# A change to a kernel

A Trainium2 kernel in raw Bass. Each change is traced through the code before it is run; then its result is given, and at the end why.

## The inputs

From the reference program:

~~~python
kernel_name = 'mk_seq_preln_d4_jaxref_r8_04e8bd'
~~~

The reference program's inputs, by name, type and shape:

~~~text
L0_attn_x: float32 [16, 256, 128]
L0_attn_Wq: float32 [128, 1024]
L0_attn_Wk: float32 [128, 1024]
L0_attn_Wv: float32 [128, 1024]
L0_attn_Wo: float32 [1024, 128]
L0_attn_W_feat: float32 [64, 128]
L0_ffn_W1: float32 [512, 128]
L0_ffn_W2: float32 [128, 512]
L0_ffn_ln_g: float32 [128]
L0_ffn_ln_b: float32 [128]
L0_ffn_router_W: float32 [64, 128]
L0_ffn_router_b: float32 [64]
L0_ffn_raw_U: float32 [64, 128]
L0_ffn_raw_V: float32 [64, 128]
L0_ffn_gamma: float32 [1, 1, 128]
L1_attn_w_q: float32 [128, 1024]
L1_attn_w_kv: float32 [128, 2048]
L1_attn_w_out: float32 [1024, 128]
L1_attn_b_out: float32 [128]
L1_attn_scale: float32 [1, 16, 1, 1]
L1_ffn_kernel: float32 [128, 128]
L1_ffn_bias: float32 [128]
L1_ffn_a: float32 [128, 16]
L1_ffn_b: float32 [16, 128]
L2_attn_Win: float32 [128, 512]
L2_attn_bin: float32 [512]
L2_attn_Wx: float32 [256, 40]
L2_attn_bx: float32 [40]
L2_attn_Wdt: float32 [8, 256]
L2_attn_bdt: float32 [256]
L2_attn_A_log: float32 [256, 16]
L2_attn_Dp: float32 [256]
L2_attn_Wout: float32 [256, 128]
L2_attn_bout: float32 [128]
L2_ffn_Wg: float32 [128, 8]
L2_ffn_bg: float32 [8]
L2_ffn_W1: float32 [8, 128, 512]
L2_ffn_b1: float32 [8, 512]
L2_ffn_W2: float32 [8, 512, 128]
L2_ffn_b2: float32 [8, 128]
L2_ffn_gamma: float32 [128]
L2_ffn_beta: float32 [128]
L3_attn_Wq: float32 [128, 128]
L3_attn_Wk: float32 [128, 128]
L3_attn_Wv: float32 [128, 128]
L3_attn_Wo: float32 [128, 128]
L3_attn_delta: float32 [128]
L3_attn_G1: float32 [128, 64]
L3_attn_G2: float32 [64, 128]
L3_attn_norm_w: float32 [128]
L3_ffn_Wqkv: float32 [6, 128, 3072]
L3_ffn_q_scale: float32 [6, 64]
L3_ffn_k_scale: float32 [6, 64]
L3_ffn_Wo: float32 [6, 1024, 128]
L3_ffn_ln_g: float32 [6, 128]
L3_ffn_ln_b: float32 [6, 128]
L3_ffn_W1: float32 [6, 128, 682]
L3_ffn_b1: float32 [6, 682]
L3_ffn_W2: float32 [6, 341, 128]
L3_ffn_b2: float32 [6, 128]
~~~

## The kernel

This version passes the check below. Parts that the changes do not touch are left out, as marked.

~~~python
from contextlib import ExitStack
import numpy as np
import concourse.bass as bass
from concourse import mybir
ALU = mybir.AluOpType
ACT = mybir.ActivationFunctionType
AX_X = mybir.AxisListType.X
F32 = mybir.dt.float32
U32 = mybir.dt.uint32
BF16 = mybir.dt.bfloat16
P = 128
BATCH, SEQ, D = 16, 256, 128
TILES = BATCH * SEQ // P
GT = 4
GN = GT * P
GROUPS = TILES // GT
GB = GN // SEQ
# ... lines 18 to 23 left out
DEPTH, WINDOW = 6, 32
# ... lines 25 to 30 left out
def restart(nc, sems):
    numbers = sorted(s.num for s in sems)
# ... lines 33 to 36 left out
def spread(a, n):
    return a.unsqueeze(-1).broadcast_to([*a.shape, n])
# ... lines 39 to 55 left out
class LayerNorm:
    def __init__(self, nc, ctx, consts, bank, name, room=None):
        sb = lambda n, s: ctx.enter_context(nc.sbuf_tensor(n.replace("ln", name, 1), s, F32))
        self.ident, self.bank = consts["ident"], bank
        self.stats, self.moments = sb("ln_stats_t", [P, GT, 6]), sb("ln_moments_t", [P, GT, 2])
        self.var, self.log, self.rstd = sb("ln_var_t", [P, GT]), sb("ln_log_t", [P, GT]), sb("ln_rstd_t", [P, GT])
        self.xn, self.xnT = room or (sb("ln_xn", [P, GT, D]), sb("ln_xnT", [P, GN]))
        self.sems = signals(nc, ctx, "ln_stats ln_moments ln_var ln_log ln_rstd ln_normed ln_turned ln_ready".replace("ln_", name + "_"))
        (self.stats_done, self.moments_done, self.var_done, self.log_done, self.rstd_done, self.normed,
         self.turned, self.ready) = self.sems
    def vector(self, dve, x):
        self.gather_moments(dve, x)
        self.normalize(dve, x)
# ... lines 69 to 76 left out
    def normalize(self, dve, x):
        dve.wait_ge(self.rstd_done, 1)
        for t in range(GT):
            dve.tensor_scalar(self.xn[:, t, :], x[:, t, :], self.moments[:, t, 0:1], self.rstd[:, t:t + 1],
                              ALU.subtract, ALU.mult).then_inc(self.normed, 1)
# ... lines 82 to 97 left out
def favor_attention(nc, x, banks, consts, w):
    EPS = 1e-6 * NF
    QK_BANK, FEATURE_BANK, S_BANK, V_BANK, X_BANK = 0, 2, 4, 6, 7
    with ExitStack() as ctx:
        sb = lambda n, s: ctx.enter_context(nc.sbuf_tensor("favor_" + n, s, F32))
        ln = LayerNorm(nc, ctx, consts, banks[:, X_BANK, :], "favor_ln")
        xnT_of, v1_of = sb("xnT", [P, 2, GN]), sb("v1", [P, 2, GT, H, HD + 1])
        qs, ks = sb("qs", [P, 2, GN]), sb("ks", [P, 2, GN])
        qf, kf = sb("qf", [P, 2, GN]), sb("kf", [P, 2, GN])
        scores = sb("scores", [P, 2, GB, CAUSAL])
        den, rden = sb("den", [P, 2, GT]), sb("rden", [P, 2, GT])
        y, yT = sb("y", [P, 2, GT, D]), sb("yT", [P, PAIRS, GN])
        sems = signals(nc, ctx, "projected squared copied featured exped scored masked summed den_ready "
                                "rden_ready head_done v_projected v_copied y_turned y_copied out_ready added")
        (projected, squared, copied, featured, exped, scored, masked, summed, den_ready, rden_ready, head_done,
         v_projected, v_copied, y_turned, y_copied, out_ready, added) = sems
        sems = ln.sems + sems
# ... lines 115 to 125 left out
        def step(heads_of, make_of, parity):
# ... lines 127 to 130 left out
            schedule = Schedule({
                "moments": (A, 0, 1), "root": (A, 1, 1), "norm": (A, 2, 1), "turn_x": (A, 3, 1), "copy_x": (A, 4, 1),
                "project_v": (A * 2 * GT, 6, 2), "copy_v": (A * 2 * GT, 7, 2),
                "project": (B * PAIRS, 0, 2), "rows": (B * H, 1, 1), "features": (B * H, 2, 1), "exp": (B * H, 3, 1),
                "score": (B * H, 4, 1), "mask": (B * H, 5, 1), "values": (B * H, 6, 1), "normalize": (B * H, 7, 1),
                "turn_y": (B * PAIRS, 9, 2), "copy_y": (B * PAIRS, 10, 2)})
            with nc.Block() as block:
                @block.tensor
                def _(pe):
# ... lines 140 to 163 left out
                    def score(h):
                        pe.wait_ge(exped, 2 * h + 2)
                        for b in range(GB):
                            if h:
                                pe.wait_ge(masked, GB * (h - 1) + b + 1)
                            c = b * SEQ
                            pe.matmul(banks[:, S_BANK + b, 0:SEQ], kf[:, h % 2, c:c + P], qf[:, h % 2, c:c + SEQ],
                                      start=True, stop=True)
                            pe.matmul(banks[:, S_BANK + b, SEQ:CAUSAL], kf[:, h % 2, c + P:c + SEQ],
                                      qf[:, h % 2, c + P:c + SEQ], start=True, stop=True).then_inc(scored, 1)
# ... lines 174 to 194 left out
                    for i in range(schedule.steps):
                        schedule.run("turn_x", i, lambda _: ln.tensor(pe))
                        schedule.run("values", i, values)
                        schedule.run("score", i, score)
# ... lines 199 to 202 left out
                    if B:
# ... lines 204 to 208 left out
                        last.then_inc(out_ready, 1)
                @block.scalar
                def _(act):
# ... lines 212 to 214 left out
                    def copy_v(n):
                        act.wait_ge(v_projected, n + 1)
                        act.copy(v1_new[:, n // 2, (n % 2) * PAIRS:(n % 2 + 1) * PAIRS, 0:HD],
                                 banks[:, X_BANK, :].rearrange("p (h d) -> p h d", d=HD)).then_inc(v_copied, 1)
                    def square(h):
                        r = h % 2
                        for n, s in enumerate((qs, ks)):
                            act.wait_ge(projected, h // 2 * 2 + n + 1)
                            if h >= 2:
                                act.wait_ge(featured, 2 * (h - 2) + n + 1)
                            act.activation(s[HD:P, h % 2, :], banks[r * HD:(r + 1) * HD, QK_BANK + n, :], ACT.Square)\
                                .then_inc(squared, 1)
# ... lines 227 to 235 left out
                    for i in range(schedule.steps):
                        schedule.run("root", i, lambda _: ln.root(act))
                        schedule.run("copy_x", i, copy_x)
                        schedule.run("copy_v", i, copy_v)
                        schedule.run("copy_y", i, copy_y)
                        schedule.run("exp", i, exp)
                        schedule.run("rows", i, square)
                @block.vector
                def _(dve):
# ... lines 245 to 259 left out
                    def normalize(h):
                        dve.wait_ge(summed, h + 1)
                        out = banks[:, V_BANK, 0:GT * (HD + 1)].rearrange("p (t e) -> p t e", e=HD + 1)
                        dve.tensor_scalar(den[:, h % 2, :], out[:, :, HD], EPS, None, ALU.add).then_inc(den_ready, 1)
                        dve.wait_ge(den_ready, h + 1)
                        dve.reciprocal(rden[:, h % 2, :], den[:, h % 2, :]).then_inc(rden_ready, 1)
                        dve.wait_ge(rden_ready, h + 1)
                        if h >= 4:
                            dve.wait_ge(y_turned, h // 2 - 1)
                        dve.tensor_tensor(y[:, h // 2 % 2, :, h % 2 * HD:(h % 2 + 1) * HD], out[:, :, 0:HD],
                                          spread(rden[:, h % 2, :], HD), ALU.mult).then_inc(head_done, 1)
                    for i in range(schedule.steps):
                        schedule.run("moments", i, lambda _: ln.gather_moments(dve, xa))
                        schedule.run("norm", i, lambda _: ln.normalize(dve, xa))
                        schedule.run("normalize", i, normalize)
                        schedule.run("mask", i, mask)
                        schedule.run("rows", i, copy)
                    if B:
                        dve.wait_ge(out_ready, 1)
                        dve.tensor_tensor(xb, xb, banks[:, QK_BANK, :].rearrange("p (t d) -> p t d", d=D), ALU.add)\
                            .then_inc(added, 1)
            restart(nc, sems)
        pipeline(nc, step)
def router_ffn(nc, x, banks, consts, w):
    SIDE = 2
    DFF, NB, TOP, TAU, EPS = 512, 64, 8, 10.0, 1e-6
    CH = DFF // P
    with ExitStack() as ctx:
# ... lines 288 to 293 left out
        hT_of = sb("hT", [P, SIDE, CH, GN])
        r_of, alpha_of, left_of, phi_of, picked_of = (sb(n, [P, SIDE, GT, NB]) for n in ("r", "alpha", "left", "phi", "picked"))
        top_of, pickedT_of = sb("top", [P, SIDE, GT, TOP]), sb("pickedT", [NB, SIDE, GN])
        total_of, tanh_of, rtotal_of, coef_of = (sb(n, [P, SIDE, GT]) for n in ("total", "tanh", "rtotal", "coef"))
        steps, turned, read = signals(nc, ctx, "unit_steps unit_turned unit_read")
        sems = signals(nc, ctx, "widened gelu_done logits clipped exped alpha_ready top_ready left_ready phi_ready "
                                "total_ready tanh_ready eps_added coef_part coef_ready latent picked_part picked_ready "
                                "picked_turned picked_copied out_ready added")
        (widened, gelu_done, logits, clipped, exped, alpha_ready, top_ready, left_ready, phi_ready, total_ready,
         tanh_ready, eps_added, coef_part, coef_ready, latent, picked_part, picked_ready, picked_turned,
         picked_copied, out_ready, added) = sems
        sems = [s for ln in lns + lns2 for s in ln.sems] + [steps, turned, read] + sems
# ... lines 306 to 336 left out
        restart(nc, sems)
        with nc.Fori(0, GROUPS // SIDE) as turn:
# ... lines 339 to 341 left out
            with nc.Block() as block:
                @block.tensor
                def _(pe):
# ... lines 345 to 376 left out
                    for u in range(SIDE):
# ... lines 378 to 384 left out
                        last.then_inc(out_ready, 1)
# ... lines 386 to 414 left out
                def _(dve):
                    for u, ln in enumerate(lns):
                        ln.gather_moments(dve, group(u))
                    for u, ln in enumerate(lns):
                        ln.normalize(dve, group(u))
# ... lines 420 to 422 left out
                    for ln, ln2 in zip(lns, lns2):
                        ln2.normalize(dve, ln.xn)
# ... lines 425 to 453 left out
                    for u in range(SIDE):
                        dve.wait_ge(out_ready, u + 1)
                        dve.tensor_tensor(group(u), group(u), banks[:, R_BANK(u), :].rearrange("p (t d) -> p t d", d=D), ALU.add)\
                            .then_inc(added, 1)
            restart(nc, sems)
def cosine_attention(nc, x, banks, consts, w):
    HALF = INNER // 2
    UP = 2.0 ** 32
    N = GROUPS * PAIRS
# ... lines 463 to 466 left out
    within = lambda n: n if 0 <= n < N else None
# ... lines 468 to 473 left out
    with ExitStack() as ctx:
# ... lines 475 to 478 left out
        xn, xnT = sb("xn", [P, GT, D]), sb("xnT", [P, 2, GN])
        qk, sq = sb("qk", [P, 3, 2, GN]), sb("sq", [P, 2, GN])
        ss, inv, inv_all = sb("ss", [P, 2, SEQ]), sb("inv", [P, 2, SEQ]), sb("inv_all", [P, 2, 2, GN])
        v = sb("v", [P, 2, GT, INNER])
        probs, summed = sb("probs", [P, 2, GB, 2, ST, SEQ]), sb("summed", [P, 2, GB, 2, SEQ])
        rden, oT = sb("rden", [P, GN]), sb("oT", [P, OUTS, GN])
# ... lines 485 to 487 left out
        sems = (qk_projected, copied, squared, norm_summed, clamped, logged, inverted, unit, v_projected, v_copied, scored, exped,
                probs_summed, valued, den_logged, rden_ready, normalized, out_ready, added) = signals(
            nc, ctx, "qk_projected copied squared norm_summed clamped logged inverted unit v_projected v_copied scored exped "
            "probs_summed valued den_logged rden_ready normalized out_ready added")
# ... lines 492 to 494 left out
        with nc.Block() as block:
            @block.sync
            def _(sp):
# ... lines 498 to 505 left out
                for i in range(FIRST, LAST + 1):
                    if (n := within(i - 1)) is not None:
                        send_inverse(n)
            @block.tensor
            def _(pe):
# ... lines 511 to 547 left out
                def score(n, s):
                    pe.wait_ge(unit, 2 * n + 2)
                    if n:
                        pe.wait_ge(exped, 4 * (n - 1) + 2 * s + 2)
                    q, k = (qk[:, n % 3, m, :] for m in range(2))
                    for tile in range(ST):
                        at = s * SEQ + tile * P
                        for r in range(2):
                            rows_r = slice(r * HD, (r + 1) * HD)
                            last = pe.matmul(banks[:, S_BANK + 2 * s + r, tile * SEQ:(tile + 1) * SEQ], k[rows_r, at:at + P],
                                             q[rows_r, of_seq(s)], start=True, stop=True)
                    last.then_inc(scored, 1)
# ... lines 560 to 576 left out
                def project_out(tile):
                    g, t = tile // GT, tile % GT
                    pe.wait_ge(normalized, PAIRS * (g + 1))
                    take_x(added, tile + 1)
                    o = banks[:, X_BANK, 0:P]
                    for j in range(PAIRS):
                        pe.matmul(o, oT[:, (PAIRS * g + j) % OUTS, t * P:(t + 1) * P], w["Wo"][:, j, :], start=(j == 0), stop=False)
                    pe.matmul(o, consts["ones"][0:1, 0:P], w["bo"][:], start=False, stop=True).then_inc(out_ready, 1)
# ... lines 585 to 600 stand in the diff
                    if (g := group_at(i, 2 - PAIRS)) is not None:
                        turn_x(g)
                    if (tile := tile_at(i)) is not None:
                        project_out(tile)
            @block.scalar
            def _(act):
                def root(g):
                    act.wait_ge(var_done, g + 1)
# ... lines 609 to 617 left out
                def square(n, m):
                    act.wait_ge(copied, 2 * n + m + 1)
                    if n:
                        act.wait_ge(norm_summed, n)
                    act.activation(sq[:, m, :], qk[:, n % 3, m, :], ACT.Square).then_inc(squared, 1)
                def invert_norm(n):
                    act.wait_ge(clamped, n + 1)
                    act.activation(ss[:, n % 2, :], ss[:, n % 2, :], ACT.Ln).then_inc(logged, 1)
                    act.wait_ge(logged, n + 1)
                    if n >= 2:
                        act.wait_ge(inv_sent[n % 2], 64 * (n // 2))
                    if n == 0:
                        act.wait_ge(up_ready, 1)
                    act.activation(inv[:, n % 2, :], ss[:, n % 2, :], ACT.Exp, bias=up[:], scale=-0.5).then_inc(inverted, 1)
                def copy_v(n):
                    g, t, half = group_of(n), pair_of(n) % GT, pair_of(n) // GT
                    act.wait_ge(v_projected, n + 1)
                    if g >= 2:
                        act.wait_ge(valued, 2 * PAIRS * (g - 1))
                    act.copy(v[:, g % 2, t, half * HALF:(half + 1) * HALF], banks[:, A_BANK, :]).then_inc(v_copied, 1)
# ... lines 638 to 649 left out
                    if n:
                        act.wait_ge(normalized, n)
                    act.activation(rden[:], banks[:, DEN_BANK, :], ACT.Ln).then_inc(den_logged, 1)
                    act.wait_ge(den_logged, n + 1)
                    act.activation(rden[:], rden[:], ACT.Exp, scale=-1.0).then_inc(rden_ready, 1)
                act.preload_act_table_set(EXP_LN)
                act.wait_ge(w["loaded"], w["total"])
                act.activation(peak[:], w["scale"][:], ACT.Exp).then_inc(peak_ready, 1)
# ... lines 658 to 675 stand in the diff
                        copy_x(g)
            @block.vector
            def _(dve):
                def measure(g):
                    for t in range(GT):
                        dve.bn_stats(stats[:, t, :], tiles(g)[:, t, :]).then_inc(stats_done, 1)
                    for t in range(GT):
                        dve.wait_ge(stats_done, GT * g + t + 1)
# ... lines 684 to 711 left out
                def normalize(n):
                    dve.wait_ge(rden_ready, n + 1)
                    if n >= OUTS:
                        dve.wait_ge(out_ready, GT * (group_of(n - OUTS) + 1))
                    dve.tensor_tensor(oT[:, n % OUTS, :], banks[:, O_BANK, :], rden[:], ALU.mult).then_inc(normalized, 1)
                def add_out(tile):
                    dve.wait_ge(out_ready, tile + 1)
                    dve.tensor_tensor(x[:, tile, :], x[:, tile, :], banks[:, X_BANK, 0:P], ALU.add).then_inc(added, 1)
                dve.memset(up[:], 16.0 * float(np.log(2.0))).then_inc(up_ready, 1)
                dve.wait_ge(peak_ready, 1)
                dve.tensor_scalar(npeak[:], peak[:], -1.0, None, ALU.mult).then_inc(npeak_ready, 1)
                for i in range(FIRST, LAST + 1):
                    if (g := group_at(i, -PAIRS)) is not None:
# ... lines 725 to 734 stand in the diff
                        take(i, 1)
                    if (n := within(i - 1)) is not None:
                        unite(n)
                    if (tile := tile_at(i)) is not None:
                        add_out(tile)
            @block.gpsimd
            def _(pool):
                def sum_probs(n, s):
# ... lines 743 to 750 left out
        restart(nc, [*first, *norms, *sems, *inv_sent])
def int4_linear(nc, x, banks, consts, w):
    SIDE = 4
    RANK, QMAX = 16, 7.0
    ROUND = 1.5 * 2.0 ** 23
    with ExitStack() as ctx:
# ... lines 757 to 759 left out
        wq, low = sb("wq", [P, D]), sb("low", [RANK, SIDE, GN])
        quant, quant_max = signals(nc, ctx, "quant_steps quant_max")
        sems = signals(nc, ctx, "low_ready low_copied out_ready added")
        low_ready, low_copied, out_ready, added = sems
        sems = [s for ln in lns for s in ln.sems] + [quant, quant_max] + sems
# ... lines 765 to 793 left out
        restart(nc, sems)
        with nc.Fori(0, GROUPS // SIDE) as turn:
            mine = x[:, bass.ds(turn * SIDE * GT, SIDE * GT), :]
            group = lambda u: mine[:, u * GT:(u + 1) * GT, :]
            with nc.Block() as block:
                @block.tensor
                def _(pe):
# ... lines 801 to 805 left out
                    for u, ln in enumerate(lns):
# ... lines 807 to 812 left out
                        last.then_inc(out_ready, 1)
# ... lines 814 to 823 left out
                def _(dve):
                    for u, ln in enumerate(lns):
                        ln.gather_moments(dve, group(u))
                        if u:
                            lns[u - 1].normalize(dve, group(u - 1))
                    lns[-1].normalize(dve, group(SIDE - 1))
                    for u in range(SIDE):
                        dve.wait_ge(out_ready, u + 1)
                        dve.tensor_tensor(group(u), group(u), banks[:, SIDE + u, :].rearrange("p (t d) -> p t d", d=D), ALU.add)\
                            .then_inc(added, 1)
            restart(nc, sems)
def state_space(nc, x, banks, consts, w):
    INNER_D, NS, RANK = 256, 16, 8
    SPLIT = 3 * 32
    CH = INNER_D // P
    with ExitStack() as ctx:
        sb = lambda n, s, d=F32: ctx.enter_context(nc.sbuf_tensor("mamba_" + n, s, d))
        ln = LayerNorm(nc, ctx, consts, banks[:, 0, :], "mamba_ln")
        a_neg = sb("a_neg", [P, CH, NS])
        xs_of, gate_of, delta_of, dx_of = (sb(n, [P, 2, CH, GN]) for n in ("xs", "gate", "delta", "dx"))
        whole = sb("b_and_c", [SPLIT, 2, GN])
        parts_of = sb("parts", [SPLIT, 2, 2, GN], BF16)
        pick = sb("pick", [SPLIT, NS * P], BF16)
        v = sb("dt_in", [P, CH, GN])
        dp = ln.xn[0:RANK].rearrange("p t d -> p (t d)")
        decay, drive, state = (sb(n, [P, 2, CH, GN]) for n in ("decay", "drive", "state"))
        seen = sb("seen", [P, 3, CH, GN])
        c_wide = sb("c_wide", [P, 2, GN])
        rows = drive[0:SPLIT].rearrange("p a c n -> p (a c n)")
# ... lines 853 to 862 stand in the diff
            def _(sp):
                sp.wait_ge(w["loaded"], w["total"])
                sp.dma_start(rows, w["pick"]).then_inc(pick_loaded, 16)
                sp.wait_ge(pick_loaded, 16)
        with nc.Block() as block:
            @block.scalar
            def _(act):
                act.preload_act_table_set(EXP_LN)
# ... lines 871 to 880 left out
        restart(nc, sems)
        MEASURE, NORMALIZE, TURN, TURNED, WIDEN, SILU, LOWER, BIAS, LOWER_C, BIAS_C, LAST_DT, SPLIT_ALL, SOFTPLUS, DELTA = \
            0, 1, 2, 3, 4, 4, 6, 7, 8, 9, 10, 11, 12, 13
        def step(scan_of, make_of, parity):
# ... lines 885 to 892 left out
            with nc.Block() as block:
                @block.tensor
                def _(pe):
# ... lines 896 to 904 left out
                    def make(n):
# ... lines 906 to 917 left out
                            lower(0)
                            lower(1)
                        if n == LOWER_C:
                            pe.wait_ge(dp_biased, 1)
                            lower(2)
                            pe.wait_ge(whole_ready, 1)
                            dt(0)
                        if n == LAST_DT:
                            pe.wait_ge(whole_ready, 2)
# ... lines 927 to 932 stand in the diff
                        last.then_inc(gathered, 1)
                    for n in range(NS):
                        if S:
                            row = pick[:, n * P:(n + 1) * P]
                            if n >= 2:
                                pe.wait_ge(driven, n - 1)
# ... lines 939 to 944 stand in the diff
                        if A:
                            make(n)
                    if S:
                        gather(NS - 2)
                        gather(NS - 1)
                        if A:
                            pe.wait_ge(dt_biased, CH)
                        pe.wait_ge(gated, CH)
# ... lines 953 to 957 left out
                        last.then_inc(out_ready, 1)
                @block.scalar
                def _(act):
# ... lines 961 to 979 left out
                    for n in range(NS):
                        if S:
                            if n >= 2:
                                act.wait_ge(scanned, CH * (n - 1))
                            for c in range(CH):
                                into = decay[:, n % 2, c, :].rearrange("p (b s) -> p b s", s=SEQ)[:, :, 1:]
                                act.activation(into, delta[:, c, :].rearrange("p (b s) -> p b s", s=SEQ)[:, :, 1:], ACT.Exp,
                                               scale=a_neg[:, c, n:n + 1]).then_inc(decayed, 1)
                            act.wait_ge(c_spread, n + 1)
                            if n >= 2:
                                act.wait_ge(read_out, n - 1)
                            act.copy(c_wide[:, n % 2, :], banks[:, 4 + n % 2, :]).then_inc(c_copied, 1)
                        if A:
                            make(n)
                @block.gpsimd
                def _(pool):
                    for n in range(NS if S else 0):
                        pool.wait_ge(scanned, CH * (n + 1))
# ... lines 998 to 1005 stand in the diff
                    def bias_whole(n):
                        dve.wait_ge(lowered, n + 2)
                        dve.tensor_scalar(whole[:, n, :], banks[0:SPLIT, 1 - n, :], w["bbc"][:, n:n + 1], None, ALU.add)\
                            .then_inc(whole_ready, 1)
                    def bias_dt(c):
                        dve.wait_ge(dt_ready, c + 1)
                        dve.tensor_scalar(v[:, c, :], banks[:, 1 - c, :], w["bdt"][:, c:c + 1], None, ALU.add).then_inc(dt_biased, 1)
                    def make(n):
                        if n == MEASURE:
                            ln.gather_moments(dve, xa)
                        if n == NORMALIZE:
                            ln.normalize(dve, xa)
# ... lines 1018 to 1030 left out
                            for m, (lo, hi) in enumerate(((32, 64), (64, SPLIT))):
                                dve.wait_ge(rest, m + 1)
                                dve.tensor_copy(parts_new[lo:hi], whole[lo:hi]).then_inc(middle_part, 1)
                            dve.wait_ge(middle_part, 2)
                            dve.tensor_tensor(parts_new[64:SPLIT], whole[64:SPLIT], parts_new[64:SPLIT], ALU.subtract)\
                                .then_inc(low_part, 1)
                        if n == DELTA:
                            dve.wait_ge(mag_log, 1)
                            dve.scalar_tensor_tensor(delta_new, v[:], 0.0, mag[:], ALU.max, ALU.add).then_inc(delta_ready, 1)
# ... lines 1040 to 1045 stand in the diff
                                dve.wait_ge(scanned, CH * (n - 1))
                            dve.wait_ge(b_spread, n + 1)
# ... lines 1048 to 1064 stand in the diff
                                                     ALU.mult, ALU.add).then_inc(skip_added, 1)
                            dve.wait_ge(skip_added, c + 1)
                            dve.tensor_tensor(yT[:, c, :], yT[:, c, :], gate[:, c, :], ALU.mult).then_inc(gated, 1)
                        dve.wait_ge(out_ready, 1)
                        dve.tensor_tensor(xg, xg, banks[:, 0, :].rearrange("p (t d) -> p t d", d=D), ALU.add)\
                            .then_inc(added, 1)
            restart(nc, sems)
        pipeline(nc, step)
def expert_ffn(nc, x, banks, consts, w):
    E, TOP, DFF, EPS = 8, 2, 512, 1e-8
    CH = DFF // P
    WIDE_BANKS = (0, 1, 3)
    with ExitStack() as ctx:
# ... lines 1078 to 1080 left out
        hT = sb("hT", [P, 2, CH, GN])
# ... lines 1082 to 1084 left out
        part, weightT = sb("part", [P, TOP, GT, E]), sb("weightT", [E, GN])
        xnT_of, weight_of, acc_of = sb("xnT", [P, 2, GN]), sb("weight", [P, 2, GT, E]), sb("acc", [P, 2, GT, D])
        sums = sb("sums", [P, GT, D])
        sems = signals(nc, ctx, "logits peak_ready centred exped mass_ready rmass_ready prob_ready top_ready placed "
                                "place_copied pair_sum pair_eps rpair_ready share_ready parted weighted w_turned "
                                "w_copied bias_ready acc_ready widened gelu_done narrowed taken scaled_out shifted added")
        (logits, peak_ready, centred, exped, mass_ready, rmass_ready, prob_ready, top_ready, placed, place_copied,
         pair_sum, pair_eps, rpair_ready, share_ready, parted, weighted, w_turned, w_copied, bias_ready, acc_ready,
         widened, gelu_done, narrowed, taken, scaled_out, shifted, added) = sems
        sems = ln.sems + ln2.sems + sems
# ... lines 1095 to 1099 left out
        def step(finish_of, work_of, make_of, parity):
# ... lines 1101 to 1105 left out
            with nc.Block() as block:
# ... lines 1107 to 1175 left out
                def _(dve):
# ... lines 1177 to 1184 left out
                    def finish():
                        ln2.normalize(dve, acc_other)
                        dve.wait_ge(ln2.normed, GT)
                        dve.tensor_tensor(sums[:], ln2.xn[:], w["gamma"][:].unsqueeze(1).broadcast_to([P, GT, D]), ALU.mult)\
                            .then_inc(scaled_out, 1)
                        dve.wait_ge(scaled_out, 1)
                        dve.tensor_tensor(sums[:], sums[:], w["beta"][:].unsqueeze(1).broadcast_to([P, GT, D]), ALU.add)\
                            .then_inc(shifted, 1)
                        dve.wait_ge(shifted, 1)
                        dve.tensor_tensor(xf, xf, sums[:], ALU.add).then_inc(added, 1)
# ... lines 1195 to 1234 left out
                    for e in range(E):
                        if F and e == NORMS:
                            finish()
                        if A and e == NORMS:
                            ln.normalize(dve, xa)
# ... lines 1240 to 1251 left out
            restart(nc, sems)
# ... lines 1253 to 1260 left out
def gated_recurrence(nc, x, banks, consts, w):
    HEADS, HW, CHUNK, EPS = 2, 64, 64, 1e-5
    NC = GN // CHUNK
    SC = NC // GB
    with ExitStack() as ctx:
# ... lines 1266 to 1268 left out
        q_of, k_of, eG_of = (sb(n, [P, 2, GN]) for n in ("q", "k", "eG"))
        sgate_of, vals_of = sb("sgate", [CHUNK, 2, NC, D]), sb("vals", [CHUNK, 2, NC, D])
        z, mag, logf, G, enG = (sb(n, [P, GN]) for n in ("z", "mag", "logf", "G", "enG"))
        low, keys = sb("low", [HW, GN]), sb("keys", [CHUNK, NC, D])
        att = sb("att", [CHUNK, HEADS, NC, CHUNK])
        kv, S = sb("kv", [P, NC, D]), sb("S", [P, NC, D])
        o, osq, ms, lms, rms = sb("o", [CHUNK, NC, D]), sb("osq", [CHUNK, NC, D]), sb("ms", [CHUNK, NC * HEADS]), sb("lms", [CHUNK, NC * HEADS]), sb("rms", [CHUNK, NC * HEADS])
        oT = sb("oT", [P, GN])
        prep = signals(nc, ctx, "prep")[0]
        sems = signals(nc, ctx, "projected q_silu k_sigmoid z_biased low_copied v_ready v_copied gates gate_ready "
# ... lines 1279 to 1281 left out
                                "out_ready added")
        (projected, q_silu, k_sigmoid, z_biased, low_copied, v_ready, v_copied, gates, gate_ready, mag_ready, mag_exp,
         mag_log, logf_ready, G_ready, eG_ready, enG_ready, q_ready, k_ready, keys_turned, keys_copied, att_ready,
         att_masked, kv_ready, kv_scaled, S_ready, o_ready, o_gated, o_squared, ms_ready, ms_eps, ms_log, rms_ready,
         o_normed, o_turned, oT_ready, out_ready, added) = sems
        sems = ln.sems + [prep] + sems
        ch = lambda c: slice(c * CHUNK, (c + 1) * CHUNK)
        at = lambda first, c: banks[0:CHUNK, first + c // 4, (c % 4) * D:(c % 4 + 1) * D]
        both = lambda first: banks[0:CHUNK, first:first + 2, :].rearrange("p a (c d) -> p (a c) d", d=D)
# ... lines 1291 to 1298 left out
        def step(work_on, make_of, parity):
# ... lines 1300 to 1307 left out
            with nc.Block() as block:
                @block.tensor
                def _(pe):
# ... lines 1311 to 1356 left out
                    def way_out():
# ... lines 1358 to 1365 left out
                        last.then_inc(out_ready, 1)
# ... lines 1367 to 1416 left out
                def _(dve):
                    def mask():
                        dve.wait_ge(att_ready, 1)
                        for h in range(HEADS):
                            dve.tensor_tensor(att[:, h, :, :], banks[0:CHUNK, ATT + h, :].rearrange("p (c t) -> p c t", t=CHUNK),
                                              consts["causal"][0:CHUNK, 0:CHUNK].unsqueeze(1).broadcast_to([CHUNK, NC, CHUNK]),
# ... lines 1423 to 1454 left out
                    def decayed():
# ... lines 1456 to 1483 left out
                    if A:
                        decayed()
                    if B:
                        dve.wait_ge(out_ready, 1)
                        dve.tensor_tensor(xb, xb, banks[:, END, :].rearrange("p (t d) -> p t d", d=D), ALU.add)\
                            .then_inc(added, 1)
            restart(nc, sems)
# ... lines 1491 to 1496 left out
def local_layers(nc, x, banks, consts, t, out):
    f = "L3_ffn_"
    SCALE, UP = 8.0, 2.0 ** 32
    CH = len(MLP_CHUNKS)
    FULL, REST = sum(m == P for _, m in MLP_CHUNKS), MLP_CHUNKS[-1][1]
    N, MLPS = DEPTH * STEPS, DEPTH * GROUPS
# ... lines 1503 to 1505 left out
    within = lambda e: e if 0 <= e < 2 * N else None
# ... lines 1507 to 1510 left out
    with ExitStack() as ctx:
# ... lines 1512 to 1522 left out
        sin, sq, ssum = sb("sin", [P, 2, 2, GN]), sb("sq", [P, 2, GN]), sb("ssum", [P, 2, 2, GN])
        rot, inv_all = sb("rot", [P, ROTATED, 2, GN]), sb("inv_all", [P, 2, 2, GN])
        ss, inv = sb("ss", [P, 2, SEQ]), sb("inv", [P, 2, SEQ])
        probs, v = sb("probs", [P, 3, 4, SCORES]), sb("v", [P, 2, GT, INNER])
        rden, oT = sb("rden", [P, 2, SEQ]), sb("oT", [P, QUADS + 1, 2, GN])
        yc, msq = sb("mlp_yc", [P, GN]), sb("mlp_sq", [P, GN])
        z, gate = sb("mlp_z", [P, GN]), sb("gate", [P, CH, GN])
# ... lines 1530 to 1535 left out
        attention = (tabled, qk_projected, v_projected, cosined, sined, rotated, squared, square_summed, norm_summed, clamped, logged, inverted,
                     united, scored, masked, exped, v_copied, valued, den_logged, rden_ready, normalized, wo_done, added) = signals(
            nc, ctx, "tabled qk_projected v_projected cosined sined rotated squared square_summed norm_summed clamped logged inverted united "
            "scored masked exped v_copied valued den_logged rden_ready normalized wo_done added")
        inv_sent = signals(nc, ctx, "inv_sent_even inv_sent_odd")
        mlp = (centering, centered, mlp_squared, var_summed, var_logged, rstd_done, scaled, z_ready, gated, gate_taken, gelu_done, widened, hidden,
               mlp_out, joined, out_turned, out_added) = signals(
            nc, ctx, "centering centered mlp_squared var_summed var_logged rstd_done scaled z_ready gated gate_taken gelu_done widened hidden "
# ... lines 1544 to 1552 left out
        twice = lambda a: a.unsqueeze(1).broadcast_to([P, 2, SEQ])
# ... lines 1554 to 1633 left out
        with nc.Block() as block:
            @block.tensor
            def _(pe):
# ... lines 1637 to 1673 left out
                def score(e):
                    n, s = e // 2, e % 2
                    pe.wait_ge(united, 2 * e + 2)
                    if e:
                        pe.wait_ge(masked, 2 * e)
                    q, k = (rot[:, (2 * n + m) % ROTATED] for m in range(2))
                    for lo, hi, tile in ((0, BAND, 0), (BAND, SCORES, 1)):
                        at = s * SEQ + tile * P
                        for half in range(2):
                            for r in range(4):
                                rows_r = slice(32 * r, 32 * r + 32)
                                last = pe.matmul(banks[:, S_BANK + r, lo:hi], k[rows_r, half, at:at + P], q[rows_r, half, at:at + hi - lo],
                                                 start=(half == 0), stop=(half == 1))
                    last.then_inc(scored, 1)
# ... lines 1688 to 1710 left out
                def project_out(G, part):
                    if part == 0:
                        pe.wait_ge(normalized, 8 * G + 8)
                        take_x(added, 2 * G + 2)
# ... lines 1715 to 1721 left out
                def center_mlp(G):
                    take_x(centered, G + 1)
                    pe.wait_ge(added, 2 * G + 2)
# ... lines 1725 to 1732 left out
                def make_gate(G, c):
# ... lines 1734 to 1738 left out
                    wide(c, MLP, gated)
# ... lines 1740 to 1758 left out
                for i in range(LAST + 1):
# ... lines 1760 to 1764 left out
                    if (e := within(2 * (i - 2))) is not None:
                        score(e)
                    if i < N:
                        project(4 * i + 1)
                    if (e := within(2 * (i - 3) + 1)) is not None:
# ... lines 1770 to 1781 left out
                    if (e := within(2 * (i - 2) + 1)) is not None:
                        score(e)
# ... lines 1784 to 1793 left out
                    if (e := within(2 * (i - 2))) is not None:
# ... lines 1795 to 1804 left out
            def _(act):
# ... lines 1806 to 1812 left out
                def square(c):
                    act.wait_ge(sined, c + 1)
                    if c >= 2 and c % 2 == 0:
                        act.wait_ge(square_summed, c // 2)
                    act.activation(sq[:, c % 2, :], banks[:, QK_BANK, :], ACT.Square).then_inc(squared, 1)
                def invert_norm(n):
                    act.wait_ge(clamped, n + 1)
                    act.activation(ss[:, n % 2, :], ss[:, n % 2, :], ACT.Ln).then_inc(logged, 1)
                    act.wait_ge(logged, n + 1)
                    if n >= 2:
                        act.wait_ge(inv_sent[n % 2], 64 * (n // 2))
                    act.activation(inv[:, n % 2, :], ss[:, n % 2, :], ACT.Exp, bias=up_half[:], scale=-0.5).then_inc(inverted, 1)
                def copy_v(j):
                    G, quad = j // 2 // QUADS, quad_of(j // 2)
                    tile, half = quad % 2 * 2 + j % 2, quad // 2
                    act.wait_ge(v_projected, j + 1)
                    if G >= 2:
                        act.wait_ge(valued, 8 * (G - 1))
                    act.copy(v[:, G % 2, tile, half * INNER // 2:(half + 1) * INNER // 2], banks[:, V_BANK, :]).then_inc(v_copied, 1)
# ... lines 1832 to 1848 left out
                def take_gate(G, c):
                    m, layer = MLP_CHUNKS[c][1], G // GROUPS
                    act.wait_ge(gated, CH * G + c + 1)
# ... lines 1852 to 1860 left out
                for i in range(LAST + 1):
                    if i < N:
                        copy_v(2 * i)
                        square(4 * i)
                    if 1 <= i <= N:
                        invert_norm(i - 1)
                    if (e := within(2 * (i - 2))) is not None:
                        exp(e)
                    if i < N:
                        square(4 * i + 1)
                    if (e := within(2 * (i - 3) + 1)) is not None:
# ... lines 1872 to 1877 left out
                    if i < N:
                        copy_v(2 * i + 1)
                        square(4 * i + 2)
                    if (e := within(2 * (i - 2) + 1)) is not None:
# ... lines 1882 to 1886 left out
                    if i < N:
                        square(4 * i + 3)
                    if (e := within(2 * (i - 2))) is not None:
# ... lines 1890 to 1895 left out
            def _(dve):
# ... lines 1897 to 1923 left out
                def mask(e):
# ... lines 1925 to 1927 left out
                    for r in (0, 2):
                        dve.tensor_tensor(probs[:, e % 3, r:r + 2, :], banks[:, S_BANK + r:S_BANK + r + 2, 0:SCORES],
                                          consts["band"].unsqueeze(1).broadcast_to([P, 2, SCORES]), ALU.add).then_inc(masked, 1)
                def normalize(e):
                    n, s = e // 2, e % 2
                    dve.wait_ge(rden_ready, e + 1)
                    if n > QUADS and s == 0:
                        dve.wait_ge(wo_done, (n - QUADS - 1) // QUADS + 1)
                    dve.tensor_tensor(oT[:, n % (QUADS + 1), :, of_seq(s)], halves(banks[:, O_BANK, :]), twice(rden[:, e % 2, :]), ALU.mult)\
                        .then_inc(normalized, 1)
                def add_out(G):
                    dve.wait_ge(wo_done, G + 1)
                    for side, a in y_sides(G % GROUPS):
                        dve.tensor_tensor(a, a, seqs(banks[side, X_BANK, :]), ALU.add).then_inc(added, 1)
# ... lines 1942 to 1962 left out
                for i in range(LAST + 1):
# ... lines 1964 to 1969 left out
                    if (e := within(2 * (i - 2))) is not None:
# ... lines 1971 to 1974 left out
                    if (e := within(2 * (i - 3) + 1)) is not None:
                        normalize(e)
# ... lines 1977 to 1984 left out
                    if (e := within(2 * (i - 2) + 1)) is not None:
# ... lines 1986 to 1993 left out
                    if (e := within(2 * (i - 2))) is not None:
                        normalize(e)
# ... lines 1996 to 2029 left out
            def _(sp):
# ... lines 2031 to 2038 left out
                def next_weights(i):
# ... lines 2040 to 2057 left out
                    if step == 7:
                        sp.wait_ge(gated, CH * GROUPS * layer)
# ... lines 2060 to 2178 left out
        banks = ctx.enter_context(nc.psum_tensor("banks", [P, 8, 512], F32))
# ... lines 2180 to 2235 left out
def shape_constants():
    i = np.arange(P)
    ahead = np.arange(P + WINDOW)[None, :] - i[:, None]
    seen = np.where((ahead >= 0) & (ahead <= WINDOW), 0.0, -1e30).astype(np.float32)
    band = np.concatenate([seen, seen[:, :P]], 1)
    tri = (i[:, None] <= i[None, :]).astype(np.float32)
    return {"ident": np.eye(P, dtype=np.float32), "causal": np.concatenate([tri, np.ones((P, P), np.float32), tri], 1),
# ... lines 2243 to 2245 left out
            "inside": np.tile((np.arange(GN) % 64 != 0).astype(np.float32), (P, 1)),
# ... lines 2247 to 2283 left out
~~~

## The check

Each version is built for the chip and then run in the instruction-level simulator with its race detector on. The run must end, and the outputs must be finite and agree with the reference within bounds. A version can fail by a data race, a semaphore race, a deadlock, NaN or inf, wrong values, a read of memory that it has not written, or a refusal by the build. The simulator fills memory that was never written with NaN and refuses most reads of bytes that still belong to an earlier tile.

## Change 1, to the kernel above

~~~diff
--- before.py
+++ after.py
@@ -585,16 +585,16 @@
                 for i in range(FIRST, LAST + 1):
                     if within(i) is not None:
                         project(i, 0)
-                    if (n := within(i - 2)) is not None:
-                        score(n, 0)
                     if (n := within(i - 1)) is not None:
                         norm(n)
                     if within(i) is not None:
                         project_v(i)
                     if (n := within(i - 2)) is not None:
-                        score(n, 1)
+                        score(n, 0)
                     if within(i) is not None:
                         project(i, 1)
+                    if (n := within(i - 2)) is not None:
+                        score(n, 1)
                     if (n := within(i - 3)) is not None:
                         values(n, 0)
                         values(n, 1)
@@ -658,18 +658,18 @@
                 for i in range(FIRST, LAST + 1):
                     if (g := group_at(i, 1 - PAIRS)) is not None:
                         root(g)
+                    if within(i) is not None:
+                        square(i, 0)
+                    if (n := within(i - 1)) is not None:
+                        invert_norm(n)
+                    if within(i) is not None:
+                        copy_v(i)
                     if (n := within(i - 2)) is not None:
                         exp(n, 0)
                     if within(i) is not None:
-                        copy_v(i)
-                    if (n := within(i - 1)) is not None:
-                        invert_norm(n)
-                    if within(i) is not None:
-                        square(i, 0)
+                        square(i, 1)
                     if (n := within(i - 2)) is not None:
                         exp(n, 1)
-                    if within(i) is not None:
-                        square(i, 1)
                     if (n := within(i - 3)) is not None:
                         invert_den(n)
                     if (g := group_at(i, 2 - PAIRS)) is not None:
@@ -725,10 +725,10 @@
                         measure(g)
                     if (g := group_at(i, 1 - PAIRS)) is not None:
                         normalize_x(g)
+                    if (n := within(i - 4)) is not None:
+                        normalize(n)
                     if within(i) is not None:
                         take(i, 0)
-                    if (n := within(i - 4)) is not None:
-                        normalize(n)
                     if (n := within(i - 1)) is not None:
                         clamp(n)
                     if within(i) is not None:
@@ -853,10 +853,10 @@
         prep, pick_loaded = signals(nc, ctx, "prep pick_loaded")
         sems = signals(nc, ctx, "widened xs_ready gate_ready lowered dp_biased whole_ready high_part rest middle_part "
                                 "low_part dt_ready dt_biased mag_ready mag_exp mag_log delta_ready dx_ready b_spread "
-                                "c_spread c_copied decayed driven scanned read_out gathered skip_added gated out_ready added")
+                                "c_spread c_copied decayed driven scanned read_out read_low gathered skip_added gated out_ready added")
         (widened, xs_ready, gate_ready, lowered, dp_biased, whole_ready, high_part, rest, middle_part, low_part,
          dt_ready, dt_biased, mag_ready, mag_exp, mag_log, delta_ready, dx_ready, b_spread, c_spread, c_copied, decayed,
-         driven, scanned, read_out, gathered, skip_added, gated, out_ready, added) = sems
+         driven, scanned, read_out, read_low, gathered, skip_added, gated, out_ready, added) = sems
         sems = ln.sems + [prep] + sems
         with nc.Block() as block:
             @block.sync
@@ -927,6 +927,7 @@
                             dt(1)
                     def gather(n):
                         pe.wait_ge(read_out, n + 1)
+                        pe.wait_ge(read_low, n + 1)
                         for c in range(CH):
                             last = pe.matmul(banks[:, 6 + c, :], consts["ident"], seen[:, n % 3, c, :],
                                              start=(n == 0), stop=(n == NS - 1))
@@ -939,6 +940,7 @@
                             pe.matmul(banks[:, 2 + n % 2, :], row, parts[:, 0, :], start=True, stop=True).then_inc(b_spread, 1)
                             if n >= 2:
                                 pe.wait_ge(c_copied, n - 1)
+                                pe.wait_ge(read_low, n - 1)
                             pe.matmul(banks[:, 4 + n % 2, :], row, parts[:, 1, :], start=True, stop=True).then_inc(c_spread, 1)
                             if n >= 2:
                                 gather(n - 2)
@@ -998,8 +1000,7 @@
                         pool.wait_ge(c_copied, n + 1)
                         if n >= 3:
                             pool.wait_ge(gathered, n - 2)
-                        pool.tensor_tensor(seen[:, n % 3, :, :], state[:, n % 2, :, :],
-                                           c_wide[:, n % 2:n % 2 + 1, :].broadcast_to([P, CH, GN]), ALU.mult)\
+                        pool.tensor_tensor(seen[:, n % 3, 1, :], state[:, n % 2, 1, :], c_wide[:, n % 2, :], ALU.mult)\
                             .then_inc(read_out, 1)
                 @block.vector
                 def _(dve):
@@ -1040,6 +1041,13 @@
                             dve.wait_ge(delta_ready, 1)
                             dve.wait_ge(xs_ready, CH)
                             dve.tensor_tensor(dx_new, delta_new, xs_new, ALU.mult).then_inc(dx_ready, 1)
+                    def read_first(n):
+                        dve.wait_ge(scanned, CH * n + 1)
+                        dve.wait_ge(c_spread, n + 1)
+                        if n >= 3:
+                            dve.wait_ge(gathered, n - 2)
+                        dve.tensor_tensor(seen[:, n % 3, 0, :], state[:, n % 2, 0, :], banks[:, 4 + n % 2, :], ALU.mult)\
+                            .then_inc(read_low, 1)
                     for n in range(NS):
                         if S:
                             if n >= 2:
@@ -1048,17 +1056,21 @@
                             dve.tensor_tensor(drive[:, n % 2, :, :], dx,
                                               banks[:, 2 + n % 2:3 + n % 2, :].broadcast_to([P, CH, GN]), ALU.mult)\
                                 .then_inc(driven, 1)
+                            if n:
+                                read_first(n - 1)
                         if A:
                             make(n)
                         if S:
                             dve.wait_ge(driven, n + 1)
                             if n >= 2:
                                 dve.wait_ge(read_out, n - 1)
+                                dve.wait_ge(read_low, n - 1)
                             for c in range(CH):
                                 dve.wait_ge(decayed, CH * n + c + 1)
                                 dve.tensor_tensor_scan(state[:, n % 2, c, :], decay[:, n % 2, c, :], drive[:, n % 2, c, :],
                                                        0.0, ALU.mult, ALU.add).then_inc(scanned, 1)
                     if S:
+                        read_first(NS - 1)
                         dve.wait_ge(gathered, NS)
                         for c in range(CH):
                             dve.scalar_tensor_tensor(yT[:, c, :], xs[:, c, :], w["Dp"][:, c:c + 1], banks[:, 6 + c, :],
~~~

### Trace

1. Hunks in diff order.
   - Cosine PE: `score(n, 0)` moves after `project_v(i)`, and `score(n, 1)` after `project(i, 1)`.
   - Cosine ACT: the order becomes `square(i,0)`, `invert_norm(i-1)`, `copy_v(i)`, `exp(n,0)`, `square(i,1)`, `exp(n,1)`.
   - Cosine DVE: `normalize(i-4)` moves ahead of `take(i, 0)`.
   - `state_space`: a new semaphore `read_low` is added in the name list and the tuple.
   - PE `gather(n)` also waits `read_low >= n+1`.
   - PE's `c_spread` matmul into bank 4+n%2 also waits `read_low >= n-1`.
   - Pool writes only channel 1 of `seen`.
   - DVE gains `read_first(n)`: `state` channel 0 times bank 4+n%2 into `seen` channel 0. It is called for n-1 in each trip and for NS-1 at the end, and the scans gain a `read_low` wait.

2. Cosine PE: can a moved score stall the queue? `score(n,s)` waits `unit >= 2n+2` and `exped >= 4(n-1)+2s+2`. At i=5, n=3: `unit >= 8` comes from `unite(3)`, called in DVE trip 4, and `exped >= 10` or 12 comes from `exp(2, ...)` in ACT trip 4. Both belong to an earlier trip. The relative order of `project(i,0)`, `norm`, `project_v` and `project(i,1)` is unchanged. `qk` has 3 slots: `take(5,0)` refills slot 2, last scored as n=2 in PE trip 4, ahead of `project(5,0)`. The slot stays protected in PE order if `take` waits the projection, whose body is left out.

3. Cosine ACT: does a cycle arise at i=5? `square(5,0)` waits `copied >= 11` (`take(5,0)`) and `norm_summed >= 5` (`norm(4)`). `norm(4)` needs the squares of 4, made in trip 4. `invert_norm(4)` waits `clamped >= 5`, called right after `take(5,0)`. Only then does `copy_v(5)` run, which `project(5,1)` may need for its bank. Nothing earlier on ACT needs `project(5,1)`. `exp(3,0)` follows and needs `score(3,0)`, which PE issues before `project(5,1)`. `square(5,1)` then needs `take(5,1)`. The graph runs forward, so this edit closes on the printed order.

4. Cosine DVE: does `normalize(i-4)` block `take(i,0)`? It waits `rden_ready >= i-3`, from `invert_den(i-4)` in ACT trip i-1. Its `out_ready` wait concerns an old group. Could that output sit at the end of PE trip i? Then `values(i-3, ...)`, earlier in that PE trip, would overwrite `O_BANK` ahead of it. `values` is left out, but a wait on `normalized` there would already have made the old version stall, so the output must come from a previous trip. No new cycle is visible.

5. `read_low` counts: one increment per `read_first`, hence 16 per active step. Is it reset? It stands in `sems`, which `restart(nc, sems)` clears after the block. Name and tuple positions agree, both between `read_out` and `gathered`. Only DVE increments it.

6. `read_first` early, middle and last.
   - DVE n=0: no call, then the scans of 0 raise `scanned` to 2.
   - DVE n=1: `read_first(0)` waits `scanned >= 1` and `c_spread >= 1`, and writes `seen[:,0,0]`.
   - DVE n=8: `read_first(7)` waits `scanned >= 15`, `c_spread >= 8` and `gathered >= 5`. Slot 1 was last used by n=4, and gather(4) gives `gathered` 5, issued in PE trip 6.
   - After the loop: `read_first(15)` waits `scanned >= 31`, `c_spread >= 16` and `gathered >= 13`.
   - PE gather(15) waits `read_low >= 16`, met before DVE waits `gathered >= 16`.
   
   No deadlock follows.

7. Does PE trip n block on DVE trip n? At n=8 the c matmul waits `read_low >= 7`, from `read_first(6)` in DVE trip 7 after `drive(7)`. That trip needs only `b_spread >= 8`, from PE trip 7. Gather(6) waits `read_low >= 7` and `read_out >= 7`. Pool's n=6 needs `scanned >= 14`, from DVE trip 6, and `c_copied >= 7`. All precede.

8. Memory of the split product: gather reads both channels of `seen`. Channel 0 is covered by `read_low >= n+1`, channel 1 by `read_out >= n+1`. `state` channel 0 is read by DVE before scan n+2, with a `read_low` wait; channel 1 keeps its `read_out` wait. Bank 4 is not rewritten under DVE, because the c matmul for n waits `read_low >= n-1`, the read of n-2. Shapes are [P, 512] on all three operands. VectorE has one PSUM input and starts at partition 0, so the operands are legal.

9. Who else touches bank 4+n%2 while `read_first(n)` reads it? ACT does: `act.copy(c_wide[:, n % 2, :], banks[:, 4 + n % 2, :]).then_inc(c_copied, 1)`, after `c_spread >= n+1`. `read_first(n)` waits the same `c_spread >= n+1` and not `c_copied`. Is there an indirect edge? For n=4, the DVE read of bank 4 follows both scans of 4. Those need `decayed >= 10`, which ACT raises before its copy, not after it. `drive(5)` needs `b_spread >= 6`. PE issues that matmul after `driven >= 4`, and its last preceding `c_copied` wait was for 3, in trip 4. The wait for `c_copied >= 4` in trip 5 comes after the b matmul, and it covers only the copy of n=3. Nothing requires `c_copied >= 5`.

10. The reverse direction: does ACT's copy of 4 wait for DVE's read of 4? ACT waits `c_spread >= 5` and `read_out >= 3`; neither involves `read_low >= 5`. So on the printed lines ACT and DVE read all four quadrants of bank 4 with no order between them. `read_first(15)` has the same form: after the scans, no wait includes `c_copied >= 16`.

11. Does a pair of reads matter? The Trainium skill's "PSUM — Partial Sum Buffer" page counts ScalarE read against VectorE read on one bank and quadrant as a collision, with wrong data returned. In time, ACT's copy would usually finish while DVE runs two scans, so actual overlap is unlikely; a detector that goes by ordering would still see an open pair. The passing local attention has ACT `square` wait on `sined` before reading `QK_BANK`. The DVE lines behind that signal are left out, so it gives no firm support.

12. Weighing: the reorder closes on the printed lines, and the counts, slots and matmul overwrites in the scan close too. The one open pair is the ACT copy and `read_first` on banks 4 and 5, present in every n. The forecast is a PSUM bank conflict reported as a race. It is uncertain because both accesses are reads and their usual timing keeps them apart.

Verdict before the run: it fails with a data race (chance of passing: 46 in 100).

### Result

The version failed with a data race.

~~~text
PsumBankConflict: PSUM bank conflict (core 0): DVE READ(banks) and the earlier Activation READ(banks) both use PSUM bank 4, partitions 0-31, and nothing orders them: the earlier instruction is Activation instruction #1555 and engine DVE is only synchronized with Activation instructions through #1554.
Prior Instruction I-13065 : ACT TensorCopy wait:S[c_spread]>=1 out=[dt.float32@mamba_c_wide_set:[[1024, 128], [1, 512]]] in=[dt.float32@banks_set+2048:[[4096, 128], [1, 512]]]  update:S[c_copied]++1
Current Instruction I-13292 : DVE TensorTensor wait:S[c_spread]>=1 out=[dt.float32@mamba_seen_set:[[3072, 128], [1, 512]]] in=[dt.float32@mamba_state_set:[[2048, 128], [1, 512]], dt.float32@banks_set+2048:[[4096, 128], [1, 512]]] op=AluOpType.mult  update:S[read_low]++1
~~~

## Trying a fix

Steps 9 and 10 already found this pair: `act.copy` of trip 0 (#1555, raising `c_copied`) and `read_first(0)` on DVE both read bank 4 behind only `c_spread >= 1`. DVE's knowledge of Activation ends at #1554. `read_first` must also wait `c_copied >= n + 1`; that covers its in-loop and final calls.

~~~diff
--- before.py
+++ after.py
@@ -1045,4 +1045,5 @@
                         dve.wait_ge(scanned, CH * n + 1)
                         dve.wait_ge(c_spread, n + 1)
+                        dve.wait_ge(c_copied, n + 1)
                         if n >= 3:
                             dve.wait_ge(gathered, n - 2)
~~~

Each DVE read of bank 4 or 5 now follows ACT's copy of the same n, and ACT's copy of n+2 follows `read_low >= n+1` through PE's matmul. No cycle appears: copy n needs `c_spread >= n+1` and `read_out >= n-1`, both reachable before `read_first(n)` in DVE trip n+1. Each step gives 16 copies, so the final wait is met. The remaining risk is a hidden fault in the cosine reorder, whose helpers are partly left out. Chance of passing: 84 in 100.

The patched version passed the check.

The run confirms that the added `c_copied >= n + 1` wait cures the pair of reads and that no further fault shows in the simulator, the cosine reorder included. The kept `c_spread` wait is redundant, since ACT's copy waited for it. DVE still takes channel 0, so the change stands. "Each step gives 16 copies" is too wide: only steps with `S` do. "Behind only `c_spread >= 1`" leaves out that `read_first(0)` also waits `scanned >= 1`, which does not cover ACT's copy. Copy n also stands behind the decays of n and, from n = 2, behind `scanned >= CH * (n - 1)`. In steps with `A` it stands behind ACT's `make(n - 1)` too, whose body is left out, so the try's "No cycle appears" rests partly on lines not shown; the passing run bears it out. `read_first(15)` runs after the loop, not in a trip 16. The chip itself was not tried.

## Why change 1 failed

The deciding rule comes from the message and the PSUM page: two engines may not use one PSUM bank and quadrant together, even if both only read.

Before the change, on the printed lines, only ACT read the c banks while they held the c product; Pool took `c_wide` from SBUF after `c_copied`.

A chip is exposed: the page measures ScalarE-read with VectorE-read as an error with mostly wrong data. Whether these two reads would overlap in time on a chip was not measured.

The trace in hindsight. The forecast of failure was right, though the chance of 46 left it nearly open. Steps 9 and 10 decided it, and the message confirms them at n = 0.

Step 1, "called for n-1 in each trip", is false: `if n:` skips trip 0, as step 6 says. Step 7, "needs only `b_spread >= 8`", is false: `read_first(6)` also waits `scanned >= 13`, `c_spread >= 7` and `gathered >= 4`, and `drive` of 7 waits `scanned >= 12`; all are met earlier. Step 9, "Nothing requires `c_copied >= 5`", is too wide: Pool at n = 4 and PE in trip 6 do, but neither precedes the DVE read. Step 10, "after the scans, no wait includes `c_copied >= 16`", is too wide as well: `gathered >= NS` includes it through Pool and PE, but only after `read_first(15)`. Step 12, "present in every n", goes beyond the printed lines: in steps with `A`, DVE's `make(n)` runs before `read_first(n)` and may wait on signals that ACT raises in its own `make(n)`, after copy n; those bodies are partly left out. The message shows the pair at n = 0 only.

Steps 2 to 5 rest partly on left-out bodies; the patched version's pass supports their outcome. The result settles step 11's doubt about whether the check counts pairs of reads.

To carry over. When a change gives a PSUM bank and quadrant a second reading engine, check that the two reads are ordered, for example by one reader's wait for the other's completion signal; a shared wait on the matmul that filled the bank leaves ScalarE and VectorE reads unordered.
